# A change to a kernel

A Trainium2 kernel in raw Bass. Each change is traced through the code before it is run; then its result is given, and at the end why.

## The inputs

From the reference program:

~~~python
kernel_name = 'mk_vit_tower_cls_d1_tok_img768_r4_f1ec3d'
~~~

The reference program's inputs, by name, type and shape:

~~~text
x: float32 [64, 3, 96, 96]
cls_tok: float32 [1, 1, 192]
L0_tok_W: float32 [192, 768]
L0_tok_b: float32 [192]
L0_attn_qkv_w: float32 [576, 192]
L0_attn_qkv_b: float32 [576]
L0_attn_ln_g: float32 [192]
L0_attn_ln_b: float32 [192]
L0_ffn_f_know: float32 [128, 192, 128]
L0_ffn_r_know: float32 [128, 128, 192]
L0_ffn_W_fk: float32 [192, 64]
L0_ffn_b_fk: float32 [64]
L0_ffn_W_rk: float32 [192, 64]
L0_ffn_b_rk: float32 [64]
L0_ffn_emb_fk: float32 [128, 64]
L0_ffn_emb_rk: float32 [128, 64]
~~~

## The kernel

This version passes the check below. Parts that the changes do not touch are left out, as marked.

~~~python
import numpy as np
import concourse.bass as bass
from concourse import mybir
from contextlib import ExitStack
F32 = mybir.dt.float32
BF16 = mybir.dt.bfloat16
I32 = mybir.dt.int32
U32 = mybir.dt.uint32
ALU = mybir.AluOpType
ACT = mybir.ActivationFunctionType
AX = mybir.AxisListType
BATCH, CH, IMG, PATCH = 64, 3, 96, 16
HP = IMG // PATCH
TOK = HP * HP + 1
D = 192
DH = D // 2
HEADS, HD = 12, 16
# ... lines 18 to 20 left out
LN_EPS = 1e-5
BETA = 0.2
SCALE = HD ** -0.5
G_IMG = 8
GROUPS = BATCH // G_IMG
TILES = G_IMG // 2
SPAN = 64 + TOK
PAD = TOK + 2
SUB = G_IMG // 2 * CH * HP
LINE = PATCH * IMG
VG = 3
VGROUPS = HEADS // VG
VW = HD + 1
EXPERTS, RANK, DS, TOPK = 128, 128, 64, 4
TOKENS = BATCH * TOK
ROWS = 128
TTILES = -(-TOKENS // ROWS)
PTOK = TTILES * ROWS
LAST = TOKENS - (TTILES - 1) * ROWS
PAIRS = TTILES // 2
EARLY = (GROUPS - 1) * G_IMG * TOK // ROWS
MAX_BLOCKS = (PTOK * TOPK + EXPERTS * (ROWS - 1)) // ROWS
SB = 4
RING = 3
BODY = SB * RING
STEPS = -(-MAX_BLOCKS // BODY)
BLOCKS = STEPS * BODY
SLOTS = BLOCKS * ROWS
def tower(nc, x, cls_tok, tok_w, tok_b, qkv_w, qkv_b, ln_g, ln_b,
          f_know, r_know, w_fk, b_fk, w_rk, b_rk, emb_fk, emb_rk, out):
    ctx = ExitStack()
    with ctx:
        phase = [ctx]
        def sb(name, shape, dt=F32):
            return phase[0].enter_context(nc.sbuf_tensor(name, shape, dt))
        def sem(name):
            return ctx.enter_context(nc.semaphore(name))
        bank = [ctx.enter_context(nc.psum_tensor(f"bank{i}", [128, 512], F32)) for i in range(8)]
        h2_dram = nc.dram_tensor("h2_dram", [PTOK, D], F32, kind="Internal").ap()
        wide_dram = nc.dram_tensor("wide_dram", [SLOTS, D], F32, kind="Internal").ap()
        mid_dram = nc.dram_tensor("mid_dram", [SLOTS, RANK], F32, kind="Internal").ap()
        ident = sb("ident", [128, 128])
        ones = sb("ones", [128, 128])
        before = sb("before", [128, 128], BF16)
        after = sb("after", [128, 128], BF16)
# ... lines 66 to 78 left out
        tok_nat = sb("tok_nat", [DH, 2, CH * PATCH * PATCH])
        tok_wT = sb("tok_wT", [128, CH * HALVES, D])
        tok_bias = sb("tok_bias", [SPAN, D])
        qkv_nat = sb("qkv_nat", [DH, 6, D])
        w_qkT = sb("w_qkT", [DH, 2, 2 * HEADS, 2, HD])
        w_vT = sb("w_vT", [DH, 2, D])
        g_col = sb("g_col", [DH, 2])
        b_col = sb("b_col", [DH, 2])
# ... lines 87 to 99 left out
        embT = sb("embT", [DS, 2, EXPERTS])
        wr_nat = sb("wr_nat", [DH, 2, 2, DS])
        wrT = sb("wrT", [DS, 2, D])
        br_col = sb("br_col", [DS, 2])
# ... lines 104 to 112 stand in the diff
        owner = sb("owner", [1, 2, BLOCKS], I32)
        step_has = sb("step_has", [1, 2, STEPS])
        steps_f = sb("steps_f", [1, 2])
        steps_used = sb("steps_used", [1, 2], I32)
# ... lines 117 to 121 left out
        slots = sb("slots", [ROWS, TTILES, 2 * TOPK], I32)
        phase[0] = ExitStack()
        lines = [sb(f"lines{s}", [SUB, LINE]) for s in range(2)]
        patches = [sb(f"patches{s}", [SUB, HALVES, HP, 128]) for s in range(2)]
        pixT = sb("pixT", [128, HALVES, CH, G_IMG, 64])
# ... lines 127 to 130 left out
        va = sb("va", [SPAN, TILES])
        rr = sb("rr", [SPAN, TILES])
        rt = sb("rt", [SPAN, TILES])
        xn = sb("xn", [SPAN, TILES, D])
        xnT = sb("xnT", [DH, 2, G_IMG, TOK])
        xnT_rep = sb("xnT_rep", [DH, 2 * G_IMG, VG, TOK])
        qk_pad = sb("qk_pad", [128, 2 * QUADS * G_IMG, PAD])
        qk_sum = sb("qk_sum", [128, 2 * QUADS * G_IMG, TOK])
        qk = sb("qk", [128, 2 * QUADS, G_IMG, TOK])
        k_quad = sb("k_quad", [128, QUADS * G_IMG, HEADS_PER_QUAD, TOK])
        vals = sb("vals", [VG * TOK, G_IMG, VGROUPS, VG, VW])
        smax = sb("smax", [SPAN, 2, HEADS])
        probs = sb("probs", [SPAN, 2, HEADS, TOK])
        probsT = sb("probsT", [VG * TOK, 2, VGROUPS, SPAN])
        rsum = sb("rsum", [SPAN, HEADS])
        att = sb("att", [SPAN, HEADS, HD])
# ... lines 147 to 154 stand in the diff
        top8 = [sb(f"top8_{i}", [ROWS, 2, 8]) for i in range(2)]
        idx8 = [sb(f"idx8_{i}", [ROWS, 2, 8], U32) for i in range(2)]
        nmax = [sb(f"nmax{i}", [ROWS, 2]) for i in range(2)]
        etop = [sb(f"etop{i}", [ROWS, 2, TOPK]) for i in range(2)]
# ... lines 159 to 163 left out
        rank = sb("rank", [ROWS, TTILES, 2 * EXPERTS])
# ... lines 165 to 167 left out
        cum = sb("cum", [128, 2])
        base_c = sb("base_c", [128, 2])
        diag = sb("diag", [128, 2, 128])
        base_b = sb("base_b", [128, 2 * EXPERTS])
# ... lines 172 to 179 stand in the diff
        os_ = [sb(f"os{r}", [ROWS, SB, D]) for r in range(RING)]
        gat = [sb(f"gat{i}", [ROWS, TOPK, D]) for i in range(2)]
        comb = [sb(f"comb{i}", [ROWS, D]) for i in range(2)]
        phase[0].close()
        phase[0] = ctx
# ... lines 185 to 190 left out
        consts = sem("consts")
# ... lines 192 to 200 left out
        patch_done = sem("patch_done")
        patches_ready = sem("patches_ready")
        rep_ready = sem("rep_ready")
        st_ready = sem("st_ready")
# ... lines 205 to 210 stand in the diff
        top_ready = sem("top_ready")
        wt_step = sem("wt_step")
        slot_step = sem("slot_step")
        comb_step = [sem(f"comb_step{p}") for p in range(2)]
# ... lines 215 to 229 left out
        pT_copied = sem("pT_copied")
        pv_done = sem("pv_done")
        o_read = sem("o_read")
        h2_ready = sem("h2_ready")
# ... lines 234 to 239 stand in the diff
        x2T_copied = sem("x2T_copied")
        logit_filled = sem("logit_filled")
        logit_ready = sem("logit_ready")
        nmax_ready = sem("nmax_ready")
# ... lines 244 to 251 left out
        scattered = [sem(f"scattered{i}") for i in range(2)]
        xs_loaded = [[sem(f"xs_loaded{p}_{r}") for r in range(RING)] for p in range(2)]
        fw_loaded = [[sem(f"fw_loaded{p}_{r}") for r in range(RING)] for p in range(2)]
        t_filled = [sem(f"t_filled{p}") for p in range(2)]
        t_copied = [sem(f"t_copied{p}") for p in range(2)]
        y_filled = [sem(f"y_filled{p}") for p in range(2)]
        y_copied = [sem(f"y_copied{p}") for p in range(2)]
        y_stored = [[sem(f"y_stored{p}_{i}") for i in range(RING)] for p in range(2)]
        idx_ready = [sem(f"idx_ready{p}") for p in range(2)]
        gathered = [[sem(f"gathered{p}_{i}") for i in range(2)] for p in range(2)]
        comb_ready = [sem(f"comb_ready{p}") for p in range(2)]
        comb_out = [[sem(f"comb_out{p}_{i}") for i in range(2)] for p in range(2)]
# ... lines 264 to 267 left out
        f_view = f_know.rearrange("n (p j) r -> (n p) (j r)", j=2)
        r_view = r_know.rearrange("n r d -> (n r) d")
        SUPERS = STEPS * RING
        W_LOADS = 16
        PAIRED = 2 * PAIRS
        @block.sync
        def _(sp):
            sp.sem_inc(stored, 1)
            for i in range(2):
                sp.sem_inc(comb_out[1][i], 1)
            sp.dma_start(lines[0][:], lines_view[0:SUB, :]).then_inc(lines_loaded[0], 16)
            sp.dma_start(lines[1][:], lines_view[SUB:2 * SUB, :]).then_inc(lines_loaded[1], 16)
            n = 0
            sp.dma_start(tok_nat[:], tok_w.rearrange("(c p) k -> p c k", p=DH)).then_inc(tok_loaded, 16)
            for dst, src in (
# ... lines 283 to 294 left out
                sp.dma_start(dst, src, allow_slow_non_contiguous=True).then_inc(w_loaded, 16)
                n += 1
            sp.wait_ge(w_loaded, 16 * n)
            for a in range(2):
                sp.dma_start(tok_bias[64 * a:64 * a + 1, :], cls_tok[0]).then_inc(cls_loaded, 16)
            sp.wait_ge(consts, 1)
            sp.dma_start(h2_dram[TOKENS:PTOK, :], zeros[0:PTOK - TOKENS, 0:D]).then_inc(zeroed, 16)
            def zero_slots(g):
                for dram, width in ((wide_dram, D), (mid_dram, RANK)):
                    k = SLOTS * width // 128 // ZW // GROUPS
                    view = dram.rearrange("(p r) d -> p (r d)", p=128).rearrange("p (k z) -> p k z", z=ZW)
                    sp.dma_start(view[:, bass.ds(g * k, k), :], zeros[:, None, :].to_broadcast([128, k, ZW]))\
                      .then_inc(zeroed, 16)
            def store_group(g):
                sp.wait_ge(h2_ready, TILES * (g + 1))
                for a in range(2):
                    rows = h2_dram[bass.ds(g * G_IMG * TOK, G_IMG * TOK), :]
                    view = rows.rearrange("(t a n) d -> n t a d", a=2, n=TOK)
                    sp.dma_start(view[:, :, a, :], h2[64 * a:64 * a + TOK]).then_inc(stored, 16)
            def load_lines(g1):
                for s in range(2):
                    sp.wait_ge(patches_ready, 2 * (g1 - 1) + s + 1)
                    row = g1 * (2 * SUB) + s * SUB
                    sp.dma_start(lines[s][:], lines_view[bass.ds(row, SUB), :]).then_inc(lines_loaded[s], 16)
            load_lines(1)
            with sp.Fori(0, GROUPS - 2) as g:
                load_lines(g + 2)
                zero_slots(g)
# ... lines 323 to 366 stand in the diff
            with sp.Fori(0, PAIRS) as p:
                for i in range(2):
                    store_out(2 * p + i, i, ROWS)
            store_out(PAIRED, 0, LAST)
            for i in range(2):
                sp.wait_ge(comb_out[1][i], 16 * (PAIRS + (1 - i)) + 1)
        @block.gpsimd
        def _(pool):
# ... lines 375 to 379 left out
            pool.memset(zeros[:], 0.0).then_inc(consts, 1)
            link(pool.memset(ident[:], 0.0))
            link(pool.affine_select(out=ident[:], in_=ident[:], compare_op=ALU.not_equal, fill=1.0,
                                    base=0, pattern=[[-1, 128]], channel_multiplier=1))
            link(pool.iota(part_i[:], pattern=[[0, 1]], base=0, channel_multiplier=1))
            pool.memset(ones[:], 1.0).then_inc(consts, 1)
            def head_masks():
# ... lines 387 to 389 left out
                pool.affine_select(out=head_mask[:], in_=head_mask[:], compare_op=ALU.is_ge, fill=0.0,
                                   base=TOK - 1, pattern=[[TOK, VG], [0, VW]], channel_multiplier=-1)\
                    .then_inc(consts, 1)
            def routing_constants():
# ... lines 394 to 407 left out
                pool.memset(zeros_bf[:], 0.0).then_inc(consts, 1)
            def regroup(g1, s):
                pool.wait_ge(lines_loaded[s], 16 * (g1 + 1))
                take(pool)
                if not (isinstance(g1, int) and g1 == 0):
                    pool.wait_ge(ring_filled, 10 * (g1 - 1) + 2 * s + 2)
                    take(pool)
                for half in range(HALVES):
                    w = LINE // HALVES
                    src = lines[s][:, half * w:(half + 1) * w].rearrange("q (r w c) -> q w r c", r=8, c=PATCH)
# ... lines 418 to 420 left out
            def group(g, more):
                pool.wait_ge(h_ready, 2 * (g + 1))
                pool.wait_ge(res_used, g + 1)
                pool.tensor_tensor(h_res[:], h[:], v_bias[:, None, :].to_broadcast([SPAN, TILES, D]),
                                   ALU.add).then_inc(res_ready, 1)
                n = QUADS * G_IMG
                for k in range(2):
# ... lines 428 to 431 left out
                    pool.tensor_tensor(qk_sum[:, q * n:(q + 1) * n, :], v[:, :, 0:TOK], v[:, :, 2:PAD],
                                       ALU.add).then_inc(sums_ready, 1)
# ... lines 434 to 446 left out
            pool.wait_ge(zeroed, 16 * (1 + 2 * GROUPS))
            def scatter_x2(t, i):
                pool.wait_ge(slot_ready, t + 1)
                take(pool)
                for e in range(TOPK):
                    pool.indirect_dma_start(wide_dram, bass.IndirectOffsetOnAxis(ap=slot_now[i][:, e:e + 1], axis=0),
                                            x2t[i][:], None).then_inc(scattered[i], 16)
# ... lines 454 to 457 left out
            def expert_rows(layer):
                width = (RANK, D)[layer]
                used = pool.value_load(steps_used[0:1, layer:layer + 1], min_val=1, max_val=STEPS)
                with pool.Fori(0, STEPS) as s, pool.If(s < used):
                    for r in range(RING):
                        pool.wait_ge(y_copied[layer], s * (BODY // 2) + 2 * r + 4)
                        rows = wide_dram[bass.ds((s * RING + r) * (SB * ROWS), SB * ROWS), 0:width]
                        pool.dma_start(rows.rearrange("(k p) d -> p k d", p=ROWS), os_[r][:, :, 0:width])\
                            .then_inc(y_stored[layer][r], 16)
                for r in range(RING):
                    pool.wait_ge(y_stored[layer][r], used * 16)
# ... lines 469 to 479 left out
            def scatter_mid(t, i, k):
                pool.wait_ge(comb_ready[0], t + 1)
                take(pool)
                for e in range(TOPK):
                    pool.indirect_dma_start(
                        mid_dram, bass.IndirectOffsetOnAxis(ap=slot_put[i][:, TOPK + e:TOPK + e + 1], axis=0),
                        comb[i][:, 0:RANK], None).then_inc(comb_out[0][i], 16)
# ... lines 487 to 498 left out
            for i in range(2):
                pool.wait_ge(gathered[1][i], 64 * (PAIRS + (1 - i)))
        @block.tensor
        def _(pe):
            pe.sem_inc(x2T_filled, 2)
            pe.sem_inc(p_transposed, 2)
            pe.sem_inc(hot_used, 2)
            for layer in range(2):
                pe.sem_inc(y_filled[layer], 2 * RING)
            fills = [0]
            fill_banks = [bank[(3, 4, 6, 7)[n % 4]] for n in range(15)] + [bank[7], bank[0], bank[1]]
            def filled(ins):
# ... lines 511 to 572 left out
            def to_pixels(g1, u0):
                for s in range(2):
                    pe.wait_ge(patches_ready, 2 * g1 + s + 1)
# ... lines 576 to 582 left out
            def embed(g1, j, first):
                f, t = divmod(j, 2)
                if j == 0:
                    pe.wait_ge(ring_emptied, 10 * g1 + 4 + 2)
                if t == 0 and not first:
                    pe.wait_ge(v_masked, 4 * g1 - 1 + f)
# ... lines 589 to 680 left out
            pe.wait_ge(consts, 2)
# ... lines 682 to 695 left out
            pe.wait_ge(consts, 4)
            pe.wait_ge(o_read, TILES * GROUPS + 1)
            pe.wait_ge(scores_read, TILES * GROUPS + 2)
            pe.matmul(bank[4][:, 0:256], zeros_bf[:, 0:128], zeros_bf[:], start=True, stop=False,
                      skip_group_check=True)
            def route_transpose(t, i):
                pe.wait_ge(x2t_ready, t + 1)
# ... lines 703 to 706 left out
                last.then_inc(x2T_filled, 1)
# ... lines 708 to 714 left out
            def route(t, i, then):
                pe.wait_ge(hot_ready, t + 1)
                for e in range(TOPK):
                    last = pe.matmul(bank[4][:, 0:256], before[:], hot[i][:, :, e, :], start=False, stop=False,
                                     skip_group_check=True)
                last.then_inc(rank_filled, 1)
                if then is not None:
                    route_transpose(then, i)
                pe.wait_ge(rank_copied, t + 1)
                for e in range(TOPK):
                    last = pe.matmul(bank[4][:, 0:256], after[:], hot[i][:, :, e, :], start=False, stop=False,
                                     skip_group_check=True)
                last.then_inc(hot_used, 1)
                if then is not None:
                    route_logits(then, i)
# ... lines 730 to 732 left out
            with pe.Fori(0, PAIRS - 1) as p:
                for i in range(2):
                    route(2 * p + i, i, 2 * p + 2 + i)
            route(PAIRED - 2, 0, PAIRED)
            route(PAIRED - 1, 1, None)
            route(PAIRED, 0, None)
            pe.wait_ge(plan_ev, 1)
            for r in range(2):
                last = pe.matmul(bank[5][:, r:r + 1], upto[:], nblk[:, r:r + 1], start=True, stop=True)
            last.then_inc(plan_ps, 1)
            pe.wait_ge(plan_ev, 2)
            for r in range(2):
                last = pe.matmul(bank[6][:, r * 128:(r + 1) * 128], ones[:], diag[:, r, :], start=True, stop=True)
            last.then_inc(plan_ps, 1)
            pe.wait_ge(plan_ev, 3)
            for r in range(2):
                last = pe.matmul(bank[7][0:1, r * BLOCKS:(r + 1) * BLOCKS], ones_bf[:], passed[:, r, :],
                                 start=True, stop=True)
            last.then_inc(plan_ps, 1)
            pe.wait_ge(plan_ev, 4)
            def experts(layer):
                parts = (2, 1)[layer]
                kp = (DH, RANK)[layer]
# ... lines 756 to 776 stand in the diff
                            pe.wait_ge(y_copied[layer], s * (BODY // 2) + n // 2 + 1)
                        pe.wait_ge(t_copied[layer], s * BODY + n + 3)
                        dst = bank[2 + (n // 2) % 2][:, (k % 2) * 256:(k % 2) * 256 + width]
                        for j in range(parts):
                            w = fw[r][0:kp, k, j * 128:(j + 1) * 128] if layer == 0 else fw[r][:, k, 0:D]
                            last = pe.matmul(dst, xsT[n % 2][0:kp, j * ROWS:(j + 1) * ROWS], w,
                                             start=j == 0, stop=j == parts - 1)
                        if k % 2 == 1:
                            last.then_inc(y_filled[layer], 1)
            experts(0)
            experts(1)
        @block.scalar
        def _(act):
# ... lines 790 to 793 left out
            for layer in range(2):
                act.sem_inc(t_copied[layer], 2)
            act.wait_ge(consts, 1)
            for a, n, w in ((pixT[:].rearrange("p a b c d -> p (a b c) d"), HALVES * CH * G_IMG, 64),
                            (qk_pad[:], 2 * QUADS * G_IMG, PAD),
                            (k_quad[:].rearrange("p a b c -> p (a b) c"), QUADS * G_IMG * HEADS_PER_QUAD, TOK)):
# ... lines 800 to 802 left out
            def pixels(g1, u0):
                for u in range(4):
                    s, half = divmod(u, 2)
                    act.wait_ge(ring_filled, u0 + u + 1)
                    if u == 0 and not (isinstance(g1, int) and g1 == 0):
                        act.wait_ge(patch_done, 2 * g1)
                    src = bank[u % 2][:, 0:HP * SUB].rearrange("p (k b n) -> p k b n", k=CH, b=4)
                    dst = pixT[:, half, :, s * 4:(s + 1) * 4, 1:TOK]
                    act.activation(dst, src, ACT.Copy).then_inc(ring_emptied, 1)
            def projections(g):
                for f in range(2):
                    act.wait_ge(xn_transposed, 2 * g + f + 1)
                    src = bank[2 + 3 * f][0:DH, :].rearrange("p (k a n) -> p k a n", k=2, a=4)[:, :, :, 0:TOK]
                    act.activation(xnT[:, :, 4 * f:4 * f + 4, :], src, ACT.Copy).then_inc(xnT_copied, 1)
                act.wait_ge(xnT_copied, 2 * (g + 1))
                act.activation(xnT_rep[:], xnT[:].rearrange("p k (i o) n -> p (k i) o n", o=1)
                               .to_broadcast([DH, 2 * G_IMG, VG, TOK]), ACT.Copy).then_inc(rep_ready, 1)
# ... lines 820 to 829 left out
            def quads(g):
                act.wait_ge(cat_ready, 2 * g + 3)
                for hh in range(HEADS_PER_QUAD):
                    rows = slice(32 * hh, 32 * hh + 32)
# ... lines 834 to 844 left out
            def attention(g, more):
                projections(g)
                quads(g)
                if more:
# ... lines 849 to 859 left out
            with act.Fori(0, GROUPS - 1) as g:
                attention(g, True)
            attention(GROUPS - 1, False)
            def route_T(t, i):
                act.wait_ge(x2T_filled, t + 3)
                act.activation(x2T[i][:].rearrange("p j n -> p (j n)"), bank[i][0:DH, 0:2 * ROWS], ACT.Copy)\
                   .then_inc(x2T_copied, 1)
            def route_exp(t, i):
                act.wait_ge(nmax_ready, t + 1)
                for r in range(2):
                    act.activation(escr[i][:, r, :], logit[i][:, r, :], ACT.Exp, bias=nmax[i][:, r:r + 1],
                                   accum_out=zsum[i][:, r:r + 1])
                    last = act.activation(etop[i][:, r, :], top8[i][:, r, 0:TOPK], ACT.Exp,
                                          bias=nmax[i][:, r:r + 1])
                last.then_inc(exp_done, 1)
            def route_rank(t, i):
# ... lines 876 to 895 stand in the diff
                used = act.value_load(steps_used[0:1, layer:layer + 1], min_val=1, max_val=STEPS)
                with act.Fori(0, STEPS) as s, act.If(s < used):
                    for n in range(BODY):
                        act.wait_ge(t_filled[layer], s * BODY + n + 1)
                        act.activation(xsT[n % 2][0:kp, 0:cols], bank[n % 2][0:kp, 0:cols], ACT.Copy)\
                           .then_inc(t_copied[layer], 1)
            act.wait_ge(plan_ev, 4)
            experts(0)
            experts(1)
        @block.vector
        def _(dve):
# ... lines 907 to 911 left out
            dve.sem_inc(cat_ready, 2)
            dve.sem_inc(scores_read, 2)
            dve.sem_inc(o_read, 1)
            dve.sem_inc(res_used, 1)
# ... lines 916 to 932 stand in the diff
            link(dve.tensor_scalar(tmp_col[:], neigh[:], 0.0, SCALE * (1 + BETA), ALU.is_equal, ALU.mult))
            link(dve.scalar_tensor_tensor(qk_scale[:, 0:1], neigh[:], -SCALE * BETA, tmp_col[:], ALU.mult, ALU.add))
            link(dve.memset(qk_scale[:, 1:2], 1.0))
            fills = [0]
            fill_banks = [bank[(3, 4, 6, 7)[n % 4]] for n in range(15)] + [bank[7], bank[0], bank[1]]
# ... lines 938 to 944 left out
            for c in range(6):
                b = got()
                for j in range(2):
                    if c < 4:
                        src = b[0:DH, j * DH:(j + 1) * DH].rearrange("p (n o k) -> p n o k", o=1, k=HD)
                        last = dve.tensor_copy(w_qkT[:, j, c * 6:(c + 1) * 6], src.to_broadcast([DH, 6, 2, HD]))
                    else:
                        last = dve.tensor_copy(w_vT[:, j, (c - 4) * DH:(c - 3) * DH], b[0:DH, j * DH:(j + 1) * DH])
# ... lines 953 to 956 left out
            link(dve.tensor_tensor(emb_sq[:], emb[:], emb[:], ALU.mult))
            link(dve.tensor_reduce(emb_n2[:], emb_sq[:], axis=AX.X, op=ALU.add))
            link(dve.tensor_scalar(emb_a[:], emb_n2[:], 1e-30, None, ALU.max))
            inverse_root(emb_y[:], emb_a[:], emb_t[:], emb_y_step, 0)
            link(dve.tensor_tensor(emb_n1[:], emb_n2[:], emb_y[:], ALU.mult))
            link(dve.tensor_scalar(emb_n1[:], emb_n1[:], 1e-8, None, ALU.add))
# ... lines 963 to 972 left out
            for j in range(2):
                dve.tensor_scalar(w_qkT[:, j].rearrange("p a b c -> p (a b c)"),
                                  w_qkT[:, j].rearrange("p a b c -> p (a b c)"), g_col[:, j:j + 1], None, ALU.mult)
                dve.tensor_scalar(w_vT[:, j, :], w_vT[:, j, :], g_col[:, j:j + 1], None, ALU.mult)
            dve.wait_ge(consts, 3)
            for m in range(G_IMG):
# ... lines 979 to 981 left out
            for b, v in ((bank[3], 1.0), (bank[4], 0.0), (bank[6], 0.0)):
# ... lines 983 to 986 left out
            def embedded(g1, f):
                dve.wait_ge(patch_done, 2 * g1 + f + 1)
                if f == 0 and not (isinstance(g1, int) and g1 == 0):
                    dve.wait_ge(res_ready, g1)
                dve.tensor_tensor(h[:, 2 * f:2 * f + 2, :],
                                  bank[2 + 3 * f][0:SPAN, 0:2 * D].rearrange("p (t d) -> p t d", t=2),
                                  tok_bias[:, None, :].to_broadcast([SPAN, 2, D]), ALU.add).then_inc(h_ready, 1)
                dve.wait_ge(h_ready, 2 * g1 + f + 1)
                take(dve)
                for j in range(2 * f, 2 * f + 2):
                    last = dve.bn_stats(st[:, j, :], h[:, j, :])
                if f == 1:
                    last.then_inc(st_ready, 1)
            def variance(g1):
                dve.wait_ge(st_ready, 3 * g1 + 1)
                take(dve)
                for j in range(TILES):
                    last = dve.bn_aggr(mv[:, j, :], st[:, j, :])
# ... lines 1005 to 1013 stand in the diff
                    dve.tensor_scalar(xn[:, j, :], h[:, j, :], mv[:, j, 0:1], rr[:, j:j + 1],
                                      ALU.subtract, ALU.mult).then_inc(xn_ready, 1)
            def values(g, f):
                mask = head_mask[:, None, :, 0:HD].to_broadcast([VG * TOK, 2 * VGROUPS, VG, HD])
                dve.wait_ge(v_filled, 4 * g + f + 1)
                src = bank[2 + 3 * (f % 2)][0:VG * TOK, 0:2 * D]
                dve.tensor_tensor(vals[:, 2 * f:2 * f + 2].rearrange("p m a b c -> p (m a) b c")[:, :, :, 0:HD],
                                  src.rearrange("p (a b c) -> p a b c", b=VG, c=HD), mask, ALU.mult)\
                   .then_inc(v_masked, 1)
            def cat(g, k):
                n = QUADS * G_IMG
                q = 1 - k
                dve.wait_ge(sums_ready, 2 * g + k + 1)
                dve.scalar_tensor_tensor(
                    qk[:, q * QUADS:(q + 1) * QUADS].rearrange("p a b c -> p (a b) c"),
                    qk_sum[:, q * n:(q + 1) * n, :], neigh[:, 0:1], qk_pad[:, q * n:(q + 1) * n, 1:1 + TOK],
                    ALU.mult, ALU.add).then_inc(cat_ready, 1)
            def softmax_in(g, j):
                b = bank[4 + 2 * (j % 2)]
# ... lines 1033 to 1039 left out
            def finish(g, j):
                dve.wait_ge(pv_done, TILES * g + j + 1)
                o = bank[3][0:SPAN, 256:256 + HEADS * VW].rearrange("p (a b) -> p a b", b=VW)
                dve.reciprocal(rsum[:], o[:, :, HD]).then_inc(fin_step, 1)
                dve.wait_ge(fin_step, TILES * g + j + 1)
                dve.tensor_tensor(att[:], o[:, :, 0:HD], rsum[:, :, None].to_broadcast([SPAN, HEADS, HD]),
                                  ALU.mult).then_inc(o_read, 1)
# ... lines 1047 to 1049 left out
                    dve.wait_ge(stored, 32 * g + 1)
                dve.tensor_tensor(h2[:, j, :], att[:].rearrange("p a b -> p (a b)"), h_res[:, j, :], ALU.add)\
                   .then_inc(h2_ready, 1)
                if j == TILES - 1:
# ... lines 1054 to 1070 stand in the diff
                if more:
                    embedded(g + 1, 1)
                softmax_in(g, 3)
# ... lines 1074 to 1089 stand in the diff
            b = got()
            dve.tensor_copy(r_bias[:], b[:, 0:256]).then_inc(setup_ev, 1)
# ... lines 1092 to 1117 stand in the diff
                dve.tensor_tensor(logit[i][:].rearrange("p r n -> p (r n)"), bank[2 + i][:, 0:256], r_bias[:],
                                  ALU.add).then_inc(logit_ready, 1)
                if weigh:
                    weight_sum(t - 1, 1 - i)
# ... lines 1122 to 1129 left out
                dve.tensor_scalar(nmax[i][:], top8[i][:, :, 0], -1.0, None, ALU.mult).then_inc(nmax_ready, 1)
# ... lines 1131 to 1136 left out
                dve.tensor_copy(idxf[:, bass.ds(t, 1)].rearrange("p t r k -> p (t r) k"), idx8[i][:, :, 0:TOPK])\
# ... lines 1138 to 1142 left out
                dve.tensor_tensor(
                    hot[i][:].rearrange("p r k n -> p (r k) n"),
                    iota_n[:, None, :].to_broadcast([ROWS, 2 * TOPK, EXPERTS]),
                    idxf[:, bass.ds(t, 1)].rearrange("p t r k -> p (t r k)")[:, :, None].to_broadcast([ROWS, 2 * TOPK, EXPERTS]),
                    ALU.is_equal).then_inc(hot_ready, 1)
            def weight_sum(t, i):
                dve.wait_ge(exp_done, t + 3)
                dve.tensor_reduce(s4[i][:], etop[i][:], axis=AX.X, op=ALU.add).then_inc(wt_step, 1)
            def weight_den(t, i):
                dve.wait_ge(wt_step, 4 * t + 1)
                dve.scalar_tensor_tensor(den[i][:], zsum[i][:], 1e-8, s4[i][:], ALU.mult, ALU.add).then_inc(wt_step, 1)
            def weight_inv(t, i):
                dve.wait_ge(wt_step, 4 * t + 2)
                dve.reciprocal(iden[i][:], den[i][:]).then_inc(wt_step, 1)
            def weight(t, i):
# ... lines 1158 to 1171 stand in the diff
                part(PAIRED, 0)
            dve.wait_ge(hot_used, TTILES + 2)
            cnt = bank[4][:, 0:256].rearrange("p (r n) -> p r n", r=2)
            link(dve.tensor_tensor(diag[:], cnt, ident[:, None, :].to_broadcast([128, 2, 128]), ALU.mult))
            link(dve.tensor_reduce(cum[:], diag[:], axis=AX.X, op=ALU.add))
            link(dve.tensor_scalar(cnt_i[:], cum[:], float(ROWS - 1), None, ALU.add))
# ... lines 1178 to 1181 left out
            link(dve.tensor_copy(cum[:], bank[5][:, 0:2]))
            link(dve.tensor_tensor(base_c[:], cum[:], nblk[:], ALU.subtract))
            link(dve.tensor_scalar(base_c[:], base_c[:], float(ROWS), None, ALU.mult))
            for r in range(2):
                last = dve.tensor_scalar(diag[:, r, :], ident[:], base_c[:, r:r + 1], None, ALU.mult)
# ... lines 1187 to 1191 left out
            link(dve.tensor_copy(base_b[:], bank[6][:, 0:256]))
            dve.wait_ge(plan_ps, 3)
            link(dve.tensor_scalar(owner[:].rearrange("p r b -> p (r b)"), bank[7][0:1, 0:2 * BLOCKS],
                                   float(EXPERTS - 1), None, ALU.min))
            link(dve.tensor_scalar(step_has[:], bank[7][0:1, 0:2 * BLOCKS].rearrange("p (r s n) -> p r s n", r=2, n=BODY)[:, :, :, 0],
                                   float(EXPERTS), None, ALU.is_lt))
            link(dve.tensor_reduce(steps_f[:], step_has[:], axis=AX.X, op=ALU.add))
            dve.tensor_copy(steps_used[:], steps_f[:]).then_inc(plan_ev, 1)
            def slot(t, i, k):
                dve.tensor_tensor(srank[i][:], rank[:, bass.ds(t, 1), :].rearrange("p a b -> p (a b)"), base_b[:],
                                  ALU.add).then_inc(slot_step, 1)
# ... lines 1203 to 1212 left out
                dve.tensor_copy(slots[:, bass.ds(t, 1), :].rearrange("p a b -> p (a b)"), slotf[i][:]).then_inc(slot_step, 1)
                if not (isinstance(k, int) and k == 0):
                    dve.wait_ge(scattered[i], 64 * k)
# ... lines 1216 to 1223 left out
            def combine(layer, t, i, k):
                width = (RANK, D)[layer]
                dve.wait_ge(gathered[layer][i], 64 * k)
                w = wts[:, bass.ds(t, 1)].rearrange("p t r k -> p (t r k)")
                for e in range(TOPK):
# ... lines 1229 to 1232 left out
                    else:
                        prev = h2r[:, bass.ds(t, 1), :].rearrange("p t d -> p (t d)") if e == 0 else acc[i][:, (e - 1) % 2, 0:width]
                        dst = comb[i][:, 0:width] if e == TOPK - 1 else acc[i][:, e % 2, 0:width]
                        if e == TOPK - 1:
                            if layer == 1:
                                dve.wait_ge(comb_out[1][i], 16 * (k - 1) + 1)
                            elif not (isinstance(k, int) and k == 1):
                                dve.wait_ge(comb_out[0][i], 64 * (k - 1))
                            if layer == 0:
                                dve.tensor_copy(slot_put[i][:], slots[:, bass.ds(t, 1), :].rearrange("p a b -> p (a b)"))
                        ins = dve.scalar_tensor_tensor(dst, g, we, prev, ALU.mult, ALU.add)
# ... lines 1244 to 1246 left out
                    else:
                        ins.then_inc(comb_ready[layer], 1)
# ... lines 1249 to 1265 left out
            def experts(layer):
                width = (RANK, D)[layer]
                used = dve.value_load(steps_used[0:1, layer:layer + 1], min_val=1, max_val=STEPS)
                def step(s):
                    for q in range(BODY // 2):
                        r = q // 2
                        dve.wait_ge(y_filled[layer], s * (BODY // 2) + q + 1 + 2 * RING)
                        if q % 2 == 0 and not isinstance(s, int):
                            dve.wait_ge(y_stored[layer][r], 16 * s)
                        src = bank[2 + q % 2][:].rearrange("p (k w) -> p k w", k=2)[:, :, 0:width]
# ... lines 1276 to 1300 left out
~~~

## The check

Each version is built for the chip and then run in the instruction-level simulator with its race detector on. The run must end, and the outputs must be finite and agree with the reference within bounds. A version can fail by a data race, a semaphore race, a deadlock, NaN or inf, wrong values, a read of memory that it has not written, or a refusal by the build. The simulator fills memory that was never written with NaN and refuses most reads of bytes that still belong to an earlier tile.

## Change 1, to the kernel above

~~~diff
--- before.py
+++ after.py
@@ -104,9 +104,12 @@
         r_mat = sb("r_mat", [DH, 2, 2 * EXPERTS])
         r_bias = sb("r_bias", [128, 2 * EXPERTS])
         h2r = sb("h2r", [ROWS, TTILES, D])
-        st2 = sb("st2", [ROWS, TTILES, 6])
         mv2 = sb("mv2", [ROWS, TTILES, 2])
         rs2 = sb("rs2", [ROWS, TTILES])
+        st2 = sb("st2", [ROWS, TTILES, 6])
+        va2 = sb("va2", [ROWS, TTILES])
+        rt2 = sb("rt2", [ROWS, TTILES])
+        nb2 = sb("nb2", [ROWS, TTILES])
         x2t = [sb(f"x2t{i}", [ROWS, D]) for i in range(2)]
         idxf = sb("idxf", [ROWS, TTILES, 2, TOPK])
         wts = sb("wts", [ROWS, TTILES, 2, TOPK])
@@ -147,8 +150,6 @@
         h2 = sb("h2", [SPAN, TILES, D])
         phase[0].close()
         phase[0] = ExitStack()
-        va2 = sb("va2", [ROWS, TTILES])
-        rt2 = sb("rt2", [ROWS, TTILES])
         x2T = [sb(f"x2T{i}", [DH, 2, ROWS]) for i in range(2)]
         logit = [sb(f"logit{i}", [ROWS, 2, EXPERTS]) for i in range(2)]
         escr = [sb(f"escr{i}", [ROWS, 2, EXPERTS]) for i in range(2)]
@@ -172,8 +173,6 @@
         passed = sb("passed", [128, 2, BLOCKS], BF16)
         srank = [sb(f"srank{i}", [ROWS, 2 * EXPERTS]) for i in range(2)]
         pick = sb("pick", [ROWS, 2 * TOPK, EXPERTS])
-        phase[0].close()
-        phase[0] = ExitStack()
         xs = [sb(f"xs{r}", [ROWS, SB, D]) for r in range(RING)]
         fw = [sb(f"fw{r}", [128, SB, 256]) for r in range(RING)]
         xsT = [sb(f"xsT{i}", [128, 256]) for i in range(2)]
@@ -205,6 +204,7 @@
         rr_step = sem("rr_step")
         emb_y_step = sem("emb_y_step")
         rs2_step = sem("rs2_step")
+        nb2_ready = sem("nb2_ready")
         taken = sem("taken")
         smax_ready = sem("smax_ready")
         fin_step = sem("fin_step")
@@ -234,6 +234,7 @@
         stored = sem("stored")
         h2r_loaded = sem("h2r_loaded")
         st2_ready = sem("st2_ready")
+        va2_step = sem("va2_step")
         x2t_ready = sem("x2t_ready")
         idx_done = sem("idx_done")
         x2T_filled = sem("x2T_filled")
@@ -323,44 +324,55 @@
                 store_group(g)
             zero_slots(GROUPS - 2)
             store_group(GROUPS - 2)
-            zero_slots(GROUPS - 1)
             h2_tiles = h2_dram.rearrange("(t p) d -> p t d", p=ROWS)
             sp.wait_ge(stored, 32 * (GROUPS - 1) + 1)
             sp.dma_start(h2r[:, 0:EARLY, :], h2_tiles[:, 0:EARLY, :]).then_inc(h2r_loaded, 16)
+            zero_slots(GROUPS - 1)
             store_group(GROUPS - 1)
             sp.wait_ge(h2r_loaded, 16)
             sp.wait_ge(stored, 32 * GROUPS + 1)
             sp.wait_ge(zeroed, 16 * (1 + 2 * GROUPS))
             sp.dma_start(h2r[:, EARLY:, :], h2_tiles[:, EARLY:, :]).then_inc(h2r_loaded, 16)
-            def expert_loads(layer):
+            def expert_loads(layer, filled):
                 src = (wide_dram, mid_dram)[layer]
                 width = (D, RANK)[layer]
                 used = sp.value_load(steps_used[0:1, layer:layer + 1], min_val=1, max_val=STEPS)
-                with sp.Fori(0, STEPS) as s, sp.If(s < used):
+                def owners(s):
                     _, experts = nc.values_load_multi_w_load_instructions(
                         owner[0:1, layer, bass.ds(s * BODY, BODY)], engines=[mybir.EngineType.SP],
                         min_val=0, max_val=EXPERTS - 1,
                         skip_runtime_bounds_check_because="owner is clamped to the experts where it is computed")
+                    return experts
+                def load_rows(s, r):
+                    rows = src[bass.ds((s * RING + r) * (SB * ROWS), SB * ROWS), :]
+                    sp.dma_start(xs[r][:, :, 0:width], rows.rearrange("(k p) d -> p k d", p=ROWS))\
+                      .then_inc(xs_loaded[layer][r], 16)
+                def load_weights(experts, r):
+                    for k in range(SB):
+                        e = experts[r * SB + k]
+                        if layer == 0:
+                            sp.dma_start(fw[r][0:DH, k, :], f_view[bass.ds(e * DH, DH), :])\
+                              .then_inc(fw_loaded[0][r], 16)
+                        else:
+                            sp.dma_start(fw[r][:, k, 0:D], r_view[bass.ds(e * RANK, RANK), :])\
+                              .then_inc(fw_loaded[1][r], 16)
+                experts = owners(0)
+                for r in range(RING):
+                    load_weights(experts, r)
+                for i in range(2):
+                    sp.wait_ge(filled[i], 64 * (PAIRS + (1 - i)))
+                for r in range(RING):
+                    load_rows(0, r)
+                with sp.Fori(0, STEPS - 1) as s, sp.If(s + 1 < used):
+                    experts = owners(s + 1)
                     for r in range(RING):
-                        sp.wait_ge(y_filled[layer], 2 * (s * RING + r) + 2)
-                        rows = src[bass.ds((s * RING + r) * (SB * ROWS), SB * ROWS), :]
-                        sp.dma_start(xs[r][:, :, 0:width], rows.rearrange("(k p) d -> p k d", p=ROWS))\
-                          .then_inc(xs_loaded[layer][r], 16)
-                        for k in range(SB):
-                            e = experts[r * SB + k]
-                            if layer == 0:
-                                sp.dma_start(fw[r][0:DH, k, :], f_view[bass.ds(e * DH, DH), :])\
-                                  .then_inc(fw_loaded[0][r], 16)
-                            else:
-                                sp.dma_start(fw[r][:, k, 0:D], r_view[bass.ds(e * RANK, RANK), :])\
-                                  .then_inc(fw_loaded[1][r], 16)
+                        sp.wait_ge(y_filled[layer], 2 * (s * RING + r) + 2 + 2 * RING)
+                        load_rows(s + 1, r)
+                        load_weights(experts, r)
             sp.wait_ge(plan_ev, 4)
-            for i in range(2):
-                sp.wait_ge(scattered[i], 64 * (PAIRS + (1 - i)))
-            expert_loads(0)
-            for i in range(2):
-                sp.wait_ge(comb_out[0][i], 64 * (PAIRS + (1 - i)))
-            expert_loads(1)
+            expert_loads(0, scattered)
+            sp.wait_ge(comb_ready[0], 1)
+            expert_loads(1, comb_out[0])
             def store_out(t, i, n):
                 sp.wait_ge(comb_ready[1], t + 1)
                 sp.dma_start(out[bass.ds(t * ROWS, n), :], comb[i][0:n, :]).then_inc(comb_out[1][i], 16)
@@ -756,21 +768,24 @@
                 width = (RANK, D)[layer]
                 filled_ = t_filled[layer]
                 used = pe.value_load(steps_used[0:1, layer:layer + 1], min_val=1, max_val=STEPS)
+                def transposed(s, n):
+                    r, k = divmod(n, SB)
+                    if k == 0:
+                        pe.wait_ge(xs_loaded[layer][r], 16 * (s + 1))
+                    pe.wait_ge(t_copied[layer], s * BODY + n + 1)
+                    for j in range(parts):
+                        src = xs[r][:, k, j:D:2] if layer == 0 else xs[r][:, k, 0:RANK]
+                        last = pe.transpose(bank[n % 2][0:kp, j * ROWS:(j + 1) * ROWS], src, ident[:])
+                    last.then_inc(filled_, 1)
+                transposed(0, 0)
                 with pe.Fori(0, STEPS) as s, pe.If(s < used):
-                    def transposed(n):
-                        r, k = divmod(n, SB)
-                        if k == 0:
-                            pe.wait_ge(xs_loaded[layer][r], 16 * (s + 1))
-                        pe.wait_ge(t_copied[layer], s * BODY + n + 1)
-                        for j in range(parts):
-                            src = xs[r][:, k, j:D:2] if layer == 0 else xs[r][:, k, 0:RANK]
-                            last = pe.transpose(bank[n % 2][0:kp, j * ROWS:(j + 1) * ROWS], src, ident[:])
-                        last.then_inc(filled_, 1)
-                    transposed(0)
                     for n in range(BODY):
                         r, k = divmod(n, SB)
                         if n + 1 < BODY:
-                            transposed(n + 1)
+                            transposed(s, n + 1)
+                        else:
+                            with pe.If(s + 1 < used):
+                                transposed(s + 1, 0)
                         if k == 0:
                             pe.wait_ge(fw_loaded[layer][r], 16 * SB * (s + 1))
                         if k % 2 == 0:
@@ -876,20 +891,32 @@
                 act.wait_ge(rank_filled, t + 1)
                 act.activation(rank[:, bass.ds(t, 1), :].rearrange("p a b -> p (a b)"), bank[4][:, 0:256],
                                ACT.Copy).then_inc(rank_copied, 1)
+            def route_x2(t, i):
+                act.wait_ge(x2T_filled, t + 1)
+                act.activation(x2t[i][:], h2r[:, bass.ds(t, 1), :].rearrange("p t d -> p (t d)"), ACT.Identity,
+                               bias=nb2[:, bass.ds(t, 1)], scale=rs2[:, bass.ds(t, 1)]).then_inc(x2t_ready, 1)
+            def route(t, i, transposed, normalised):
+                route_exp(t, i)
+                route_rank(t, i)
+                if transposed is not None:
+                    route_T(transposed, i)
+                if normalised is not None:
+                    route_x2(normalised, i)
+            act.wait_ge(nb2_ready, 1)
+            for i in range(2):
+                route_x2(i, i)
             for i in range(2):
                 route_T(i, i)
-            with act.Fori(0, PAIRS - 1) as p:
+                route_x2(2 + i, i)
+            act.wait_ge(nb2_ready, 2)
+            with act.Fori(0, PAIRS - 2) as p:
                 for i in range(2):
-                    route_exp(2 * p + i, i)
-                    route_rank(2 * p + i, i)
-                    route_T(2 * p + 2 + i, i)
-            route_exp(PAIRED - 2, 0)
-            route_rank(PAIRED - 2, 0)
-            route_T(PAIRED, 0)
-            route_exp(PAIRED - 1, 1)
-            route_rank(PAIRED - 1, 1)
-            route_exp(PAIRED, 0)
-            route_rank(PAIRED, 0)
+                    route(2 * p + i, i, 2 * p + 2 + i, 2 * p + 4 + i)
+            route(PAIRED - 4, 0, PAIRED - 2, PAIRED)
+            route(PAIRED - 3, 1, PAIRED - 1, None)
+            route(PAIRED - 2, 0, PAIRED, None)
+            route(PAIRED - 1, 1, None, None)
+            route(PAIRED, 0, None, None)
             def experts(layer):
                 cols = (256, 128)[layer]
                 kp = (DH, RANK)[layer]
@@ -916,17 +943,22 @@
             dve.sem_inc(logit_ready, 2)
             for layer in range(2):
                 dve.sem_inc(y_copied[layer], 2)
-            def inverse_root(y, a, t, steps, n):
+            def root_guess(y, a, steps):
                 dve.tensor_scalar(y.bitcast(I32), a.bitcast(I32), -0.5, float(0x5f3759df), ALU.mult, ALU.add)\
                    .then_inc(steps, 1)
+            def root_newton(y, a, t, steps, n, i):
+                dve.wait_ge(steps, n + 3 * i + 1)
+                dve.tensor_tensor(t, y, y, ALU.mult).then_inc(steps, 1)
+                dve.wait_ge(steps, n + 3 * i + 2)
+                dve.scalar_tensor_tensor(t, t, -0.5, a, ALU.mult, ALU.mult).then_inc(steps, 1)
+                dve.wait_ge(steps, n + 3 * i + 3)
+                dve.scalar_tensor_tensor(y, t, 1.5, y, ALU.add, ALU.mult).then_inc(steps, 1)
+            ROOT = 10
+            def inverse_root(y, a, t, steps, n):
+                root_guess(y, a, steps)
                 for i in range(3):
-                    dve.wait_ge(steps, n + 3 * i + 1)
-                    dve.tensor_tensor(t, y, y, ALU.mult).then_inc(steps, 1)
-                    dve.wait_ge(steps, n + 3 * i + 2)
-                    dve.scalar_tensor_tensor(t, t, -0.5, a, ALU.mult, ALU.mult).then_inc(steps, 1)
-                    dve.wait_ge(steps, n + 3 * i + 3)
-                    dve.scalar_tensor_tensor(y, t, 1.5, y, ALU.add, ALU.mult).then_inc(steps, 1)
-                dve.wait_ge(steps, n + 10)
+                    root_newton(y, a, t, steps, n, i)
+                dve.wait_ge(steps, n + ROOT)
             dve.wait_ge(consts, 2)
             link(dve.tensor_scalar(part_b[:], part_i[:], 4, 1, ALU.logical_shift_right, ALU.bitwise_and))
             link(dve.tensor_copy(neigh[:], part_b[:]))
@@ -1005,9 +1037,12 @@
                 last.then_inc(st_ready, 1)
                 dve.wait_ge(st_ready, 3 * g1 + 2)
                 dve.tensor_scalar(va[:], mv[:, :, 1], 1 + LN_EPS, LN_EPS * LN_EPS, ALU.mult, ALU.add).then_inc(st_ready, 1)
+                dve.wait_ge(st_ready, 3 * (g1 + 1))
+                root_guess(rr[:], va[:], rr_step)
+            def newton(g1, i):
+                root_newton(rr[:], va[:], rt[:], rr_step, ROOT * g1, i)
             def normalise(g1):
-                dve.wait_ge(st_ready, 3 * (g1 + 1))
-                inverse_root(rr[:], va[:], rt[:], rr_step, 10 * g1)
+                dve.wait_ge(rr_step, ROOT * (g1 + 1))
                 for j in range(TILES):
                     if j == 0 and not (isinstance(g1, int) and g1 == 0):
                         dve.wait_ge(xn_transposed, 2 * g1)
@@ -1054,17 +1089,19 @@
                     dve.wait_ge(h2_ready, TILES * (g + 1))
                     dve.sem_inc(res_used, 1)
             def attention(g, more):
-                if not more:
-                    dve.wait_ge(h2r_loaded, 16)
-                    for t in range(EARLY):
-                        dve.bn_stats(st2[:, t, :], h2r[:, t, :])
                 cat(g, 0)
                 values(g, 0)
                 cat(g, 1)
-                for f in range(1, G_IMG // 2):
-                    values(g, f)
+                values(g, 1)
+                if not more:
+                    dve.wait_ge(h2r_loaded, 16)
+                    token_stats(0, EARLY // 2)
+                values(g, 2)
+                values(g, 3)
                 softmax_in(g, 0)
                 softmax_in(g, 1)
+                if not more:
+                    token_stats(EARLY // 2, EARLY)
                 if more:
                     embedded(g + 1, 0)
                 softmax_in(g, 2)
@@ -1074,16 +1111,38 @@
                 finish(g, 0)
                 if more:
                     variance(g + 1)
+                    newton(g + 1, 0)
                 finish(g, 1)
+                if more:
+                    newton(g + 1, 1)
                 finish(g, 2)
                 if more:
+                    newton(g + 1, 2)
                     normalise(g + 1)
+                else:
+                    token_factors(0, EARLY, 0)
                 finish(g, 3)
+            def token_stats(lo, hi):
+                for t in range(lo, hi):
+                    dve.bn_stats(st2[:, t, :], h2r[:, t, :]).then_inc(st2_ready, 1)
+            def token_factors(lo, hi, part):
+                dve.wait_ge(st2_ready, hi)
+                for t in range(lo, hi):
+                    last = dve.bn_aggr(mv2[:, t, :], st2[:, t, :])
+                last.then_inc(va2_step, 1)
+                dve.wait_ge(va2_step, 2 * part + 1)
+                dve.tensor_scalar(va2[:, lo:hi], mv2[:, lo:hi, 1], LN_EPS, None, ALU.add).then_inc(va2_step, 1)
+                dve.wait_ge(va2_step, 2 * part + 2)
+                inverse_root(rs2[:, lo:hi], va2[:, lo:hi], rt2[:, lo:hi], rs2_step, ROOT * part)
+                dve.scalar_tensor_tensor(nb2[:, lo:hi], mv2[:, lo:hi, 0], -1.0, rs2[:, lo:hi], ALU.mult, ALU.mult)\
+                   .then_inc(nb2_ready, 1)
             embedded(0, 0)
             embedded(0, 1)
             b = got()
             dve.tensor_copy(embT[:].rearrange("p r d -> p (r d)"), b[0:DS, 0:256]).then_inc(setup_ev, 1)
             variance(0)
+            for i in range(3):
+                newton(0, i)
             normalise(0)
             b = got()
             dve.tensor_copy(r_mat[:].rearrange("p j n -> p (j n)"), b[0:DH, 0:512]).then_inc(setup_ev, 1)
@@ -1092,26 +1151,10 @@
             with dve.Fori(0, GROUPS - 1) as g:
                 attention(g, True)
             attention(GROUPS - 1, False)
-            dve.wait_ge(h2r_loaded, 32)
-            for t in range(EARLY, TTILES):
-                last = dve.bn_stats(st2[:, t, :], h2r[:, t, :])
-            last.then_inc(st2_ready, 1)
-            dve.wait_ge(st2_ready, 1)
-            for t in range(TTILES):
-                last = dve.bn_aggr(mv2[:, t, :], st2[:, t, :])
-            last.then_inc(st2_ready, 1)
-            dve.wait_ge(st2_ready, 2)
-            dve.tensor_scalar(va2[:], mv2[:, :, 1], LN_EPS, None, ALU.add).then_inc(st2_ready, 1)
-            dve.wait_ge(st2_ready, 3)
-            inverse_root(rs2[:], va2[:], rt2[:], rs2_step, 0)
-            dve.wait_ge(consts, 4)
             def normalised(t, i):
                 return dve.tensor_scalar(x2t[i][:], h2r[:, bass.ds(t, 1), :].rearrange("p t d -> p (t d)"),
                                          mv2[:, bass.ds(t, 1), 0:1].rearrange("p t o -> p (t o)"),
                                          rs2[:, bass.ds(t, 1)], ALU.subtract, ALU.mult)
-            def route_x2(t, i):
-                dve.wait_ge(x2T_filled, t + 1)
-                normalised(t, i).then_inc(x2t_ready, 1)
             def route_top(t, i, weigh):
                 dve.wait_ge(logit_filled, t + 1)
                 dve.wait_ge(exp_done, t + 1)
@@ -1158,14 +1201,14 @@
                 dve.wait_ge(wt_step, 4 * t + 3)
                 dve.tensor_tensor(wts[:, bass.ds(t, 1)].rearrange("p t r k -> p (t r) k"), etop[i][:],
                                   iden[i][:, :, None].to_broadcast([ROWS, 2, TOPK]), ALU.mult).then_inc(wt_step, 1)
-            for i in range(2):
-                route_x2(i, i)
+            dve.wait_ge(consts, 4)
             route_top(0, 0, False)
-            route_x2(2, 0)
+            dve.wait_ge(h2r_loaded, 32)
+            token_stats(EARLY, TTILES)
+            token_factors(EARLY, TTILES, 1)
             with dve.Fori(0, PAIRS - 1) as p:
                 for i in range(2):
                     route_top(2 * p + 1 + i, 1 - i, True)
-                    route_x2(2 * p + 3 + i, 1 - i)
             route_top(PAIRED - 1, 1, True)
             route_top(PAIRED, 0, True)
             for part in (weight_sum, weight_den, weight_inv, weight):
~~~

### Trace

1. The hunks in order.
- Allocations: `st2`, `va2`, `rt2`, new `nb2` become persistent. The close between routing and expert buffers goes, so `xs`, `fw`, `xsT`, `os_`, `gat`, `comb` sit above the routing buffers.
- Semaphores `nb2_ready` and `va2_step` are added.
- SP: the early `h2r` load goes ahead of `zero_slots(GROUPS - 1)`. `expert_loads` is peeled: weights of step 0, then the `filled` wait, then rows, then steps 1 and up in the loop.
- PE: the first transpose of step s+1 is pulled into step s.
- ACT: takes over `route_x2`; the routing loop is reshaped.
- DVE: the inverse root is split into `root_guess` and `root_newton`; token statistics come in two parts; `route_x2` leaves DVE.

2. Constants. TOK = 37, TOKENS = 2368, TTILES = 19, PAIRS = 9, PAIRED = 18, EARLY = 2072 // 128 = 16, BLOCKS = 204, BODY = 12, STEPS = 17.

3. Does the merged phase fit? Routing buffers: `rank` is 19456 B, `x2T`, `logit`, `escr` 2048 each, `pick` 4096, the rest a few KiB, near 40 KiB. Expert buffers: `xs` 9216, `fw` 12288, `xsT` 2048, `os_` 9216, `gat` 6144, `comb` 1536, about 40 KiB. The attention phase starts at the same place and holds `lines`, `patches`, `pixT` at 12288 each, `k_quad` 14208, four arrays of about 7 KiB, `vals` 6528 and more, over 100 KiB. The larger phase sets the peak; it is unchanged apart from persistent additions of a few hundred bytes.

4. Does an early writer reach attention bytes still in use? `nb2_ready` now reaches 1 before `finish(g, 3)` of the last group. ACT then writes `x2t`, which is persistent. The first phase buffer it writes is `x2T`, at the bottom, over `lines[0]`. Pool read those lines before PE filled the ring that ACT drained through `ring_filled`. Besides, PE starts routing only after `pe.wait_ge(o_read, TILES * GROUPS + 1)`, which `finish(g, 3)` raises. The last add into `h2` and SP's store of it touch the top of the attention phase, far above `x2T` and `logit`. The weight DMAs into `fw` follow `plan_ev` 4, which follows DVE's `h2r_loaded` 32, and SP issued that load only after `stored` was complete. No overlap is unordered.

5. Group statistics. `variance` raises `st_ready` to 3*(g1+1), waits for it, and `root_guess` makes `rr_step` 10*g1+1. Newton i waits for 10*g1+3*i+1, +2, +3 and adds three; after i = 2 the value is 10*(g1+1), exactly the wait in `normalise`. Group 0 calls all three in a loop; g1 = 4 gives 41 to 50; g1 = 7 ends at 80. `rr` was last read by the earlier `normalise`, which the `st_ready` waits ahead of `root_guess` cover: they count increments of DVE instructions issued after it. The counts agree.

6. Token statistics. Part 0: `token_stats(0, 8)` and `(8, 16)` give `st2_ready` 16, which equals `hi`. `va2_step` goes 1, 2 and `rs2_step` reaches 10. Part 1: tiles 16 to 18 bring `st2_ready` to 19, `va2_step` 3, 4, `rs2_step` 20. Each `bn_aggr` row feeds an operation behind the last one's increment; the Trainium skill gives VectorE a strict FIFO queue. `inverse_root` ends with a wait for its last step, so `nb2` reads finished `rs2`.

7. Can DVE's mid-group `h2r_loaded` 16 block? SP issues that load after `stored` 32*7+1, which needs groups 0 to 6 only. Tiles 0 to 15 are 2048 rows, inside the 2072 stored. The second load follows a wait for the first, so 16 has a single meaning.

8. ACT's `route_x2`: `ACT.Identity` with `bias=nb2[...]`, `scale=rs2[...]`, each [128, 1] fp32 in SBUF. The Trainium skill gives ACTIVATE as func(scale*in + bias) with per-partition pointer operands, so h*rs - mean*rs is the same value. Tiles 0 to 3 are below EARLY and follow `nb2_ready` 1; later ones follow 2. DVE had waited for `h2r` in both cases, so ACT's reads of `h2r` are ordered through it.

9. Coverage. The prologue normalises 0..3 and copies transposes 0, 1. Loop p = 0..6 handles t = 0..13: transposes 2..15, normalises 4..17. p = 3, i = 1: t = 7, transpose 9, normalise 11. The tail adds transposes 16, 17, 18 and normalises 18. `x2t_ready` reaches 19, with slots following parity.

10. Does `route_x2` overwrite a live `x2t`? It waits for `x2T_filled` t+1; with the preset 2 this means transpose t-2 finished. `slot` may still use `normalised` on DVE (the call is left out); DVE by then holds `hot_used` 21, after every PE transpose.

11. Could `nb2_ready` 2 deadlock? DVE raises it after `route_top(0, 0, False)`, which needs `logit_filled` 1, hence ACT's `route_T(0, 0)`, before that wait. `route_x2(2, 0)` and `route_x2(3, 1)` wait for `x2T_filled` 3 and 4, the same values as `route_T(0)` and `route_T(1)`. Then `weight_sum(0)` needs ACT's `route_exp(0)`, which DVE does not hold up. PE's prologue is left out, but transposes 0 and 1 need only the first two tiles. The circle stays open.

12. SP peel, layer 0. The old first-step waits were `y_filled` 2, 4, 6, met by the preset 6. The loop waits 2*(s*3+r)+8, the old number for step s+1: s = 0 gives 8, 10, 12; s = 15, r = 2 gives 102. The highest row is (16*3+2)*512+512 = 26112 = SLOTS. `xs_loaded` and `fw_loaded` gain no second batch in flight, because `y_filled` of a block follows PE's waits for it.

13. Layer 1 loads `fw` before `comb_out[0]`. Might PE still read layer 0 weights? `comb_ready[0]` 1 follows `gathered`, and Pool's `expert_rows` waits for every used step's `y_stored`, which follows `y_copied` and so all `y_filled`. Rows of `mid_dram` still wait for `comb_out[0]` 640 and 576.

14. PE's pulled-in transpose. At s, n = 11, `transposed(s + 1, 0)` waits for `t_copied` 12*(s+1)+1; minus the preset, copies 0..10 of step s have left bank 0. Its increment lets ACT overwrite `xsT[0]`, last read by matmul 10, issued earlier; the Trainium skill says matmuls complete in program order. Its `xs_loaded` 16*(s+2) needs only `y_filled` of block (s, 0), already raised. On the last used step the If skips it; `used` is at least 1, so `transposed(0, 0)` is always consumed.

15. Register use: SP now loads owners twice per layer. Whether the builder frees those registers is not shown, so nothing rests on it.

16. Weighing. No fault was found. The riskiest new access is the early `fw` fill of layer 1, closed by `sp.wait_ge(comb_ready[0], 1)` and the gather chain behind it; next is ACT's write of `x2t`, closed by `act.wait_ge(x2T_filled, t + 1)`. The forecast is a pass.

Verdict before the run: it passes the check (chance of passing: 82 in 100).

### Result

The version passed the check.

## Why change 1 passed

A near version failed with a data race:

~~~text
RaceCondition: Single-core race (core 0)
WRITE(fw0) without proper synchronization with prior op READ(rank) which is DVE instruction #778, but this WRITE is only synchronized with DVE instructions through #777. The current op is SDMA packets on HWDGE queue of SP (qSPDynamicHW) engines 0,1,2,3,4,5,6,7,8,9,10,11,12,13,14,15 (#68 on engine 0).
Prior Instruction I-3401 : DVE TensorTensor out=[dt.float32@srank0_set:[[256, 128], [1, 256]]] in=[dt.float32@rank_set:[[4864, 128], [1, 256]], dt.float32@base_b_set:[[256, 128], [1, 256]]] op=AluOpType.add  update:S[slot_step]++1
[cut]
~~~

From that version to this one:

~~~diff
--- before.py
+++ after.py
@@ -174,6 +174,4 @@
         srank = [sb(f"srank{i}", [ROWS, 2 * EXPERTS]) for i in range(2)]
         pick = sb("pick", [ROWS, 2 * TOPK, EXPERTS])
-        phase[0].close()
-        phase[0] = ExitStack()
         xs = [sb(f"xs{r}", [ROWS, SB, D]) for r in range(RING)]
         fw = [sb(f"fw{r}", [128, SB, 256]) for r in range(RING)]
~~~

The version holds because `fw` has bytes of its own beside the routing buffers. SP now issues step 0's weights right after `sp.wait_ge(plan_ev, 4)`, ahead of the `filled` waits. At that point DVE has only finished the plan: `dve.tensor_copy(steps_used[:], steps_f[:]).then_inc(plan_ev, 1)`. Its `slot` calls, which read `rank` and `base_b`, come afterwards.

The near version kept `phase[0].close()` and `phase[0] = ExitStack()` after `pick`, so `fw0` lay over `rank`. The message pairs a weight DMA's WRITE(fw0) with READ(rank) by DVE #778, the add into `srank0`. The write is ordered only through #777, likely the `steps_used` copy.

Rule, from the message and the Trainium skill's overview: engines order accesses with each other only through semaphores, so bytes that another engine read last may be reused only behind a wait that follows their last reader. Deleting the close removes the overlap rather than adding a wait.

In the earlier kernel the overlay was safe: the `scattered` waits stood before `expert_loads(0)`, and the scatters follow `slot_ready`. Row loads into `xs` still stand behind those waits.

On a chip. No chip run of this version is shown, and a pass in the simulator leaves that open.

The trace in hindsight. The forecast was right. Step 3 decided it only in part: it counts the merged phase for space and never says that the separation guards `rank` from the early weights. Step 4 checks `fw` behind `plan_ev` 4 against attention buffers only; step 16 names the layer 1 fill, not layer 0, as riskiest.

Step 1 is false in "`st2`, `va2`, `rt2`, new `nb2` become persistent": `st2` already was; the new persistent bytes are 3 × 76 = 228.

Step 13 rests partly on left-out lines: the order of Pool's gathers after `expert_rows`. Step 10 names its unseen call, and step 15 leaves register use open. The pass settles the register doubt for the build, and steps 10 and 13 for the simulated run.

To carry over. When a load is hoisted above a wait, check whether its destination reuses bytes of an earlier allocation phase whose readers that wait covered; separate allocation removes the need to wait for those readers.
